# A change to a kernel

A Trainium2 kernel in raw Bass. Each change is traced through the code before it is run; then its result is given, and at the end why.

## The inputs

From the reference program:

~~~python
kernel_name = 'mk_hybrid_d1_jaxref_r8_3cb341'
~~~

The reference program's inputs, by name, type and shape:

~~~text
L0_attn_a_x: float32 [2, 1024, 128]
L0_attn_a_W_q: float32 [1024, 128]
L0_attn_a_W_k: float32 [1024, 128]
L0_attn_a_W_v: float32 [1024, 128]
L0_attn_a_W_o: float32 [128, 1024]
L0_attn_b_W_Iq: float32 [128, 128]
L0_attn_b_W_Ik: float32 [128, 128]
L0_attn_b_W_Iw: float32 [4, 128]
L0_attn_b_gate_bias: float32 [4]
L0_attn_b_head_importance_bias: float32 [16]
L0_attn_b_W_q: float32 [128, 128]
L0_attn_b_W_k: float32 [128, 128]
L0_attn_b_W_v: float32 [128, 128]
L0_attn_b_W_gv: float32 [128, 128]
L0_attn_b_W_go: float32 [128, 128]
L0_attn_b_W_o: float32 [128, 128]
L0_ffn_router_w: float32 [8, 128]
L0_ffn_W1: float32 [8, 128, 512]
L0_ffn_b1: float32 [8, 512]
L0_ffn_W2: float32 [8, 512, 128]
L0_ffn_b2: float32 [8, 128]
~~~

## The kernel

This version passes the check below. Parts that the changes do not touch are left out, as marked.

~~~python
from contextlib import ExitStack
import concourse.bass as bass
import numpy as np
from concourse import mybir
F32 = mybir.dt.float32
BF16 = mybir.dt.bfloat16
I32 = mybir.dt.int32
ALU = mybir.AluOpType
ACT = mybir.ActivationFunctionType
AX_X = mybir.AxisListType.X
P = 128
BATCH, SEQ, D = 2, 1024, 128
TOKENS = BATCH * SEQ
TILES = TOKENS // P
QT = SEQ // P
GROUPS = TILES // 4
# ... lines 17 to 19 left out
HEADS, HD = 16, 8
IDX_HEADS, D_IDX = 4, 32
HPI = HEADS // IDX_HEADS
TOP_ROUNDS = 32 // 8
SINK = 4
ROPE_BASE = 1250
PAIRS = BATCH * IDX_HEADS
SPLITS = 6
Q_PART = [0, 1, 2, 0, 1, 0]
K_PART = [0, 0, 0, 1, 1, 2]
M_ROWS = 2
STACK = M_ROWS + SPLITS * HD
VW = HD + 1
MASKED = -1.0e30
TAKEN = -3.0e38
FUTURE = -2.0e38
FLOOR = -1.0e38
SINK_KEY = 3.0e38
EXPERTS, FF = 8, 512
FC = FF // P
CAP = 320
SLOTS = TOKENS + (EXPERTS - 1) * CAP
# ... lines 42 to 48 stand in the diff
    if w <= 256:
        n = 512 // w
        n = min(n, HPI)
        return [(h, n, 0, w) for h in range(0, HPI, n)]
    return [(h, 1, c, min(512, w - c)) for h in range(HPI) for c in range(0, w, 512)]
MX_BASE = [0]
KB_BASE = [0]
# ... lines 56 to 61 stand in the diff
ETILE = []
_n = 0
for _g in EGROUPS:
    ETILE.append(_n)
    _n += len(_g[2])
GTILES = _n
class Banks:
    def __init__(self, ready, freed):
        self.ready, self.freed = ready, freed
        self.index, self.engine, self.nth, self.count = {}, [], [], {"act": 0, "dve": 0}
    def add(self, key, engine):
        self.index[key] = len(self.engine)
# ... lines 74 to 85 left out
def hybrid_block(nc, x, Wq_a, Wk_a, Wv_a, Wo_a, W_Iq, W_Ik, gate_bias, W_q, W_k, W_v, W_gv, W_go, W_o,
                 router_w, W1, b1, W2, b2, rope_cos, rope_sin, out):
    with ExitStack() as ctx:
        def sb(name, shape, dt=F32):
            return ctx.enter_context(nc.sbuf_tensor(name, shape, dt))
        def sem(name):
            return ctx.enter_context(nc.semaphore(name))
        def dram(name, shape, dt=F32):
            return nc.dram_tensor(name, shape, dt, kind="Internal").ap()
        PS = ctx.enter_context(nc.psum_tensor("PS", [P, 8, 512], F32))
        ident = sb("ident", [P, P])
        ident_b = sb("ident_b", [P, P], BF16)
        ident4_b = sb("ident4_b", [P, HPI, P], BF16)
# ... lines 99 to 103 left out
        X = sb("X", [P, TILES, D])
        XN = sb("XN", [P, TILES, D])
        XNT = sb("XNT", [P, TOKENS])
# ... lines 107 to 117 left out
        b1T = sb("b1T", [P, EXPERTS * FC])
        b2r = sb("b2r", [1, EXPERTS * D])
        gbr = sb("gbr", [1, PAIRS])
        neg_gb = sb("neg_gb", [P, PAIRS])
        W1s = sb("W1s", [P, EXPERTS, FF])
# ... lines 123 to 129 stand in the diff
        XG = arena[:, 0:GTILES * D].rearrange("p (j d) -> p j d", d=D)
        XGT = [arena[:, 4736 + 512 * i:4736 + 512 * (i + 1)] for i in range(2)]
        H = [arena[:, 5760 + 2048 * i:5760 + 2048 * (i + 1)].rearrange("p (f n) -> p f n", f=FC) for i in range(2)]
# ... lines 133 to 150 stand in the diff
        SG = [sb(f"SG{i}", [P, D]) for i in range(2)]
        rcos = arena[:, 0:1024]
        rsin = arena[:, 1024:2048]
# ... lines 154 to 160 stand in the diff
        rden = sb("rden", [P, HPI])
        lg = sb("lg", [P, TILES, EXPERTS])
        r8a = sb("r8a", [P, TILES, EXPERTS])
        r8b = sb("r8b", [P, TILES, EXPERTS])
        ex = sb("ex", [P, TILES, EXPERTS])
# ... lines 166 to 177 left out
        x_loaded = sem("x_loaded")
        wa_loaded = [sem(f"wa_loaded{i}") for i in range(4)]
        small_loaded = sem("small_loaded")
        experts_loaded = sem("experts_loaded")
        consts_set = sem("consts_set")
        pool_step = sem("pool_step")
        arena_zeroed = sem("arena_zeroed")
        slots_zeroed = sem("slots_zeroed")
        ps_ready = sem("ps_ready")
        act_freed, dve_freed = sem("act_freed"), sem("dve_freed")
        var_ready, std_ready, xn_ready, xnT_ready = sem("var_ready"), sem("std_ready"), sem("xn_ready"), sem("xnT_ready")
        dve_step = sem("dve_step")
        prepared = sem("prepared")
        g_ready, u_ready, m_ready = sem("g_ready"), sem("u_ready"), sem("m_ready")
        logit_ready, exp_ready, onehot_ready, skey_ready, kr_ready, pos_ready = (
            sem("logit_ready"), sem("exp_ready"), sem("onehot_ready"), sem("skey_ready"), sem("kr_ready"), sem("pos_ready"))
        scattered = sem("scattered")
        group_loaded = [sem(f"group_loaded{g}") for g in range(len(EGROUPS))]
        xgT_ready, h_ready, y_ready, y_stored, gathered = (
            sem("xgT_ready"), sem("h_ready"), sem("y_ready"), sem("y_stored"), sem("gathered"))
        idx_ready, idx_stored = sem("idx_ready"), sem("idx_stored")
        rope_loaded, parts_ready = sem("rope_loaded"), sem("parts_ready")
# ... lines 200 to 206 stand in the diff
            sem("mx_ready"), sem("mx_read"), sem("mh_ready"), sem("mt_ready"), sem("mrow_ready"))
# ... lines 208 to 217 stand in the diff
        for k in PREP:
            bk.add(k, "act")
        def plan_xt(k):
            for g in range(GROUPS):
                bk.add(("xT", k, g), "act")
        def plan_residual(k):
            for g in range(GROUPS):
                bk.add(("res", k, g), "dve")
        def plan_ffn(f):
            bk.add(("logits", f), "dve")
            bk.add(("counts", f), "dve")
            for g in range(GROUPS):
# ... lines 230 to 251 left out
        for o in range(2):
            for c in range(GROUPS):
# ... lines 254 to 260 left out
        plan_residual(1)
        plan_xt(4)
        plan_ffn(1)
        Y_STORES = 16 * sum(1 + (rows[-1] < P) for _, _, rows in EGROUPS)
        LN_AT = {0: 0, 1: 1, 2: 2, 4: 3}
# ... lines 266 to 283 stand in the diff
                n, o, part, par = k
                if isinstance(n, int):
                    return parts_by_pair[n, o, part, :, par].rearrange("a d t -> d a t")
                return parts_by_pair[bass.ds(n, 1), o, part, :, par].rearrange("n a d t -> d (n a) t")
        class Idx:
            def __getitem__(self, k):
# ... lines 290 to 292 left out
                return idx_by_pair[o, bass.ds(n, 1)].rearrange("n d t -> (n d) t")
        part_n, idx_n = Parts(), Idx()
        parts_by_pair = dram("parts_by_pair", [PAIRS, 2, 3, 2, 2, HD, SEQ], BF16)
        idx_by_pair = dram("idx_by_pair", [2, PAIRS, D_IDX, SEQ])
        @block.sync
        def _(sp):
# ... lines 299 to 316 left out
            sp.dma_start(XS[0:whole * P, :].rearrange("(p j) d -> p (j d)", p=P),
                         arena[:, 8192:8192 + whole * D]).then_inc(slots_zeroed, 16)
            sp.dma_start(XS[whole * P:SLOTS, :], arena[0:SLOTS - whole * P, 8192:8192 + D]).then_inc(slots_zeroed, 16)
# ... lines 320 to 340 left out
            for o in range(2):
                sp.wait_ge(idx_ready, GROUPS * (o + 1))
# ... lines 343 to 345 left out
            for o in range(2):
                for c in range(GROUPS):
                    i = GROUPS * o + c
                    b, t0 = c // 2, (c % 2) * 512
                    sp.wait_ge(parts_ready, i + 1)
                    for a in range(3):
                        for hi in range(IDX_HEADS):
                            sp.dma_start(parts_by_pair[b * IDX_HEADS + hi, o, a].rearrange("a b d t -> (a b d) t")
                                         [:, t0:t0 + 512], parts[i % 2][32 * hi:32 * hi + 32, a, :]
                                         ).then_inc(parts_stored[i % 2], 16)
            for i in range(2):
                sp.wait_ge(parts_stored[i], 16 * 12 * GROUPS)
            sp.wait_ge(idx_stored, 16 * 4)
            sp.wait_ge(v_ready, TILES)
# ... lines 360 to 385 stand in the diff
                sp.wait_ge(res_ready, g + 1)
                sp.dma_start(ot[:, 4 * g:4 * g + 4, :], X[:, 4 * g:4 * g + 4, :]).then_inc(out_stored, 16)
            sp.wait_ge(out_stored, 16 * GROUPS)
        @block.gpsimd
        def _(pool):
            steps = [0]
            def step(ins):
                steps[0] += 1
                ins.then_inc(pool_step, 1)
            def settle():
                pool.wait_ge(pool_step, steps[0])
            step(pool.memset(ones[:, :], 1.0))
# ... lines 398 to 414 left out
            pool.sem_inc(consts_set, 1)
            pool.memset(arena[:, 8192:8192 + SLOTS // P * D], 0.0).then_inc(arena_zeroed, 1)
# ... lines 417 to 420 left out
            pool.sem_inc(consts_set, 1)
            def move_tokens(f):
# ... lines 423 to 425 left out
                for t in range(TILES):
                    pool.indirect_dma_start(out=XS[:, :], out_offset=bass.IndirectOffsetOnAxis(ap=pos[:, t:t + 1], axis=0),
                                            in_=XN[:, t, :], in_offset=None).then_inc(scattered, 16)
                pool.wait_ge(y_stored, Y_STORES * (f + 1))
                pool.wait_ge(scattered, 16 * TILES * (f + 1))
                for t in range(TILES):
                    pool.indirect_dma_start(out=XN[:, t, :], out_offset=None, in_=YS[:, :],
# ... lines 433 to 442 stand in the diff
                step(pool.memset(KS[s][0:M_ROWS, :, :], 1.0))
# ... lines 444 to 457 stand in the diff
                    pool.affine_select(out=kv[:, w - P:w], in_=kv[:, w - P:w], pattern=[[-1, P]], compare_op=ALU.is_ge,
                                       fill=FUTURE, base=0, channel_multiplier=1).then_inc(key_step, 1)
                    pool.wait_ge(key_step, 3 * j + 2)
                    pool.memset(kv[:, 0:SINK], SINK_KEY).then_inc(key_step, 1)
# ... lines 462 to 484 stand in the diff
                pool.wait_ge(iter_go, it + 1)
                pool.sem_inc(iter_seen, 1)
            move_tokens(1)
        @block.scalar
        def _(act):
            def copy_out(key, dst, src, done, func=ACT.Copy, **kw):
                act.activation(dst, src, func, **kw).then_inc(done, 1)
            for i in range(2):
                k = bk.read(act, f"wbT{i}")
                src = PS[:, k, :].rearrange("p (a d) -> p a d", d=P)
                act.copy(wbT[:, 4 * i:4 * i + 4, :], src).then_inc(prepared, 1)
                if i == 0:
                    for o in range(2):
                        pr = src[:, 2 + o, :].rearrange("p (c r) -> p c r", r=2)
                        dw = wswT[:, o, :].rearrange("p (c r) -> p c r", r=2)
                        act.copy(dw[:, :, 0], pr[:, :, 1]).then_inc(prepared, 1)
                        act.copy(dw[:, :, 1], pr[:, :, 0]).then_inc(prepared, 1)
# ... lines 502 to 504 left out
                act.sem_inc(act_freed, 1)
            k = bk.read(act, "small")
            act.copy(rwT[:, :], PS[:, k, 0:EXPERTS]).then_inc(prepared, 1)
            act.copy(b1T[:, :], PS[:, k, 64:64 + EXPERTS * FC]).then_inc(prepared, 1)
            act.mul(neg_gb[:, :], PS[:, k, 128:128 + PAIRS], -1.0).then_inc(prepared, 1)
            act.wait_ge(prepared, 9)
            act.sem_inc(act_freed, 1)
            for i in range(2):
                k = bk.read(act, f"woT{i}")
                act.copy(wo_t[:, 4 * i:4 * i + 4, :], PS[:, k, :].rearrange("p (a d) -> p a d", d=P)).then_inc(act_freed, 1)
            for j, name in enumerate(("AT", "C")):
                for i in range(4):
                    k = bk.read(act, f"{name}{i}")
                    act.copy(big[:, j, 512 * i:512 * i + 512], PS[:, k, :]).then_inc(act_freed, 1)
            def transposed(k):
                if k in (0, 1, 2, 4):
# ... lines 521 to 523 left out
                    act.activation(std[:, :], meanvar[:, :, 1], ACT.Sqrt, bias=eps[:, 0:1]).then_inc(std_ready, 1)
                if k == 3:
                    act.wait_ge(xn_ready, TILES * (k + 1))
                for g in range(GROUPS):
                    b = bk.read(act, ("xT", k, g))
                    act.copy(XNT[:, 512 * g:512 * g + 512], PS[:, b, :]).then_inc(act_freed, 1)
            transposed(0)
            for b in range(BATCH):
                k = bk.read(act, ("G", b))
                act.copy(G[:, b, :], PS[:, k, 0:P]).then_inc(act_freed, 1)
                for i in range(4):
# ... lines 535 to 537 left out
                    act.copy(big[:, 2, 512 * i:512 * i + 512], PS[:, k, :]).then_inc(act_freed, 1)
                k = bk.read(act, ("M", b))
                act.mul(M[:, b, :], PS[:, k, 0:P], DK_A ** -0.5).then_inc(act_freed, 1)
            def ffn(f):
                act.wait_ge(logit_ready, f + 1)
                act.activation(ex[:, :, :], r8a[:, :, :], ACT.Exp).then_inc(exp_ready, 1)
                if f == 0:
                    act.wait_ge(slots_zeroed, 32)
                for g in range(GROUPS):
                    k = bk.read(act, ("keyrow", f, g))
                    act.copy(KR[:, 512 * g:512 * g + 512], PS[:, k, :]).then_inc(act_freed, 1)
                for g, (e, s0, rows) in enumerate(EGROUPS):
                    n = sum(rows)
                    for c in range(1, FC, 2):
# ... lines 552 to 554 left out
                        act.activation(H[g % 2][:, c, 0:n], PS[:, k, 0:n], ACT.Relu,
                                       bias=b1T[:, FC * e + c:FC * e + c + 1]).then_inc(act_freed, 1)
# ... lines 557 to 560 left out
                    act.copy(XG[:, j:j + full, :], y[:, 0:full, :]).then_inc(h_ready, 1)
                    if rows[-1] < P:
                        act.copy(XG[0:rows[-1], j + full, :], y[0:rows[-1], full, :]).then_inc(h_ready, 1)
                    h_count[0] += 1 + (rows[-1] < P)
                    act.wait_ge(h_ready, h_count[0])
                    act.sem_inc(act_freed, 1)
                    act.sem_inc(y_ready, 1)
# ... lines 568 to 571 left out
            for o in range(2):
                for c in range(GROUPS):
                    k = bk.read(act, ("idx", o, c))
                    act.copy(big[:, o, 512 * c:512 * c + 512], PS[:, k, :]).then_inc(idx_ready, 1)
                    act.wait_ge(idx_ready, GROUPS * o + c + 1)
                    act.sem_inc(act_freed, 1)
            act.wait_ge(idx_stored, 64)
            for t in range(TILES):
                k = bk.read(act, ("vg", t))
                act.activation(GO[:, t, :], PS[:, k, 256:384], ACT.Sigmoid).then_inc(sg_ready, 1)
                if t >= 2:
# ... lines 583 to 628 stand in the diff
                act.wait_ge(key_ready, NU)
                act.wait_ge(ft_ready, NU)
                act.sem_inc(iter_done, 1)
                act.wait_ge(iter_go, it + 1)
                act.sem_inc(iter_seen, 1)
# ... lines 634 to 637 left out
        def _(pe):
            def mm(out_, lhsT, rhs, start=True, stop=True):
                return pe.matmul(out_, lhsT, rhs, start=start, stop=stop, skip_group_check=True)
# ... lines 641 to 650 left out
            mm(PS[:, k, 128:128 + PAIRS], ones[0:1, :], gbr[:, :]).then_inc(ps_ready, 1)
# ... lines 652 to 659 left out
            for name in ("AT", "C"):
                if name == "C":
                    pe.wait_ge(act_freed, bk.nth[bk.index["woT1"]])
                for i in range(4):
                    par, c0 = i // 2, 4 * (i % 2)
# ... lines 665 to 677 left out
            def after_act(key):
                pe.wait_ge(act_freed, bk.nth[bk.index[key]])
# ... lines 680 to 705 left out
            def ffn(f, k_ln):
# ... lines 707 to 713 left out
                mm(PS[:, k, 0:2 * P], ones[:, :], og[:, :, :, :].rearrange("p a t e -> p (a t e)")).then_inc(ps_ready, 1)
# ... lines 715 to 731 left out
                for g, (e, s0, rows) in enumerate(EGROUPS):
                    n = sum(rows)
                    after_dve(("gx", f, g))
                    for c in range(FC):
                        k = bk.fill(pe, ("h", f, g, c))
                        mm(PS[:, k, 0:n], W1s[:, e, P * c:P * c + P], XGT[g % 2][:, 0:n]).then_inc(ps_ready, 1)
# ... lines 738 to 751 left out
            for o in range(2):
                for c in range(GROUPS):
                    after_act(("xT", 2, c))
                    k = bk.fill(pe, ("idx", o, c))
                    mm(PS[:, k, :], wbT[:, o, :], XNT[:, 512 * c:512 * c + 512]).then_inc(ps_ready, 1)
            for o in range(2):
                for c in range(GROUPS):
                    for name, w in (("rope", wbT[:, 2 + o, :]), ("ropesw", wswT[:, o, :])):
                        k = bk.fill(pe, (name, o, c))
                        mm(PS[:, k, :], w, XNT[:, 512 * c:512 * c + 512]).then_inc(ps_ready, 1)
            for t in range(TILES):
                k = bk.fill(pe, ("vg", t))
# ... lines 764 to 774 stand in the diff
                    for c in range(0, w, 512):
# ... lines 776 to 850 stand in the diff
                pe.wait_ge(o_ready, NU)
                pe.sem_inc(iter_done, 1)
                pe.wait_ge(iter_go, it + 1)
                pe.sem_inc(iter_seen, 1)
            transposes(3)
            for g in range(GROUPS):
                after_act(("xT", 3, g))
                k = bk.fill(pe, ("res", 1, g))
                for a in range(4):
                    t = 4 * g + a
                    ins = mm(PS[:, k, P * a:P * a + P], XNT[:, P * t:P * t + P], wbT[:, 7, :])
# ... lines 862 to 865 left out
        def _(dve):
            steps = [0]
            def step(ins):
                steps[0] += 1
                ins.then_inc(dve_step, 1)
# ... lines 871 to 875 left out
            def layer_norm(k):
# ... lines 877 to 887 left out
                for t in range(TILES):
                    dve.tensor_scalar(XN[:, t, :], X[:, t, :], meanvar[:, t, 0:1], rstd[:, t:t + 1],
                                      ALU.subtract, ALU.mult).then_inc(xn_ready, 1)
            def residual(k):
# ... lines 892 to 895 left out
                dve.wait_ge(dve_freed, bk.nth[bk.index[("res", k, GROUPS - 1)]])
# ... lines 897 to 903 left out
            def ffn(f):
# ... lines 905 to 907 left out
                best, e_m8, prob, pw, rin, dropped, base, over = (r1[:, i, :] for i in range(8))
# ... lines 909 to 972 left out
                for g in range(GROUPS):
                    xs = X[:, 4 * g:4 * g + 4, :]
                    ins = dve.tensor_tensor(xs, xs, XN[:, 4 * g:4 * g + 4, :], ALU.add)
# ... lines 976 to 988 left out
            for o in range(2):
                for c in range(GROUPS):
# ... lines 991 to 993 left out
                    dve.tensor_tensor(rt[0], PS[:, k, :], rcos[:, cols], ALU.mult).then_inc(dve_freed, 1)
                    k = bk.read(dve, ("ropesw", o, c))
                    dve.tensor_tensor(rt[1], PS[:, k, :], rsin[:, cols], ALU.mult).then_inc(dve_freed, 1)
                    dve.wait_ge(dve_freed, bk.nth[bk.index[("ropesw", o, c)]])
                    do(dve.tensor_tensor(rt[0], rt[0], rt[1], ALU.add))
                    if i >= 2:
                        dve.wait_ge(parts_stored[i % 2], 16 * 12 * (i // 2))
                    pt = parts[i % 2]
                    do(dve.tensor_copy(pt[:, 0, :], rt[0]))
                    do(dve.tensor_tensor(rt[0], rt[0], pt[:, 0, :], ALU.subtract))
                    do(dve.tensor_copy(pt[:, 1, :], rt[0]))
                    dve.tensor_tensor(pt[:, 2, :], rt[0], pt[:, 1, :], ALU.subtract).then_inc(parts_ready, 1)
                    dve.wait_ge(parts_ready, i + 1)
            dve.wait_ge(consts_set, 2)
            for t in range(TILES):
                k = bk.read(dve, ("vg", t))
                dve.wait_ge(sg_ready, 2 * t + 2)
                b, kb = t // QT, t % QT
                dve.tensor_tensor(VALL[:, b * IDX_HEADS:(b + 1) * IDX_HEADS, kb, :, 0:HD],
                                  PS[:, k, 0:P].rearrange("p (n h d) -> p n h d", n=IDX_HEADS, h=HPI),
                                  SG[t % 2][:, :].rearrange("p (n h d) -> p n h d", n=IDX_HEADS, h=HPI),
# ... lines 1015 to 1076 stand in the diff
                dve.sem_inc(iter_seen, 1)
            dve.wait_ge(sg_ready, 2 * TILES)
            for t in range(TILES):
                b, kb = t // QT, t % QT
                dve.tensor_tensor(XN[:, t, :].rearrange("p (n c) -> p n c", n=IDX_HEADS),
                                  OALL[:, b * IDX_HEADS:(b + 1) * IDX_HEADS, kb, :],
                                  GO[:, t, :].rearrange("p (n c) -> p n c", n=IDX_HEADS), ALU.mult).then_inc(xn_ready, 1)
# ... lines 1084 to 1113 left out
~~~

## The check

Each version is built for the chip and then run in the instruction-level simulator with its race detector on. The run must end, and the outputs must be finite and agree with the reference within bounds. A version can fail by a data race, a semaphore race, a deadlock, NaN or inf, wrong values, a read of memory that it has not written, or a refusal by the build. The simulator fills memory that was never written with NaN and refuses most reads of bytes that still belong to an earlier tile.

## Change 1, to the kernel above

~~~diff
--- before.py
+++ after.py
@@ -42,7 +42,7 @@
 EROWS = 2 * P
 EREST = CAP - EROWS
 ORDER = [0, 2, 4, 6, 7, 5, 3, 1]
-UNITS = [(s, qt) for s in range(2) for qt in ORDER]
+UNITS = [(hi, qt) for hi in range(IDX_HEADS) for qt in ORDER]
 NU = len(UNITS)
 def max_items(qt):
     w = P * (qt + 1)
@@ -56,6 +56,11 @@
 for _s, _qt in UNITS:
     MX_BASE.append(MX_BASE[-1] + len(max_items(_qt)))
     KB_BASE.append(KB_BASE[-1] + _qt + 1)
+AHEAD = 2
+LAG_BIAS, LAG_MAX, LAG_PV, LAG_OUT = 1, 2, 3, 4
+SLOTS8 = 2 * TOP_ROUNDS
+def share(items, slots, r):
+    return items[len(items) * r // slots:len(items) * (r + 1) // slots] if r < slots else []
 EGROUPS = [(0, 512 * g, [P] * 4) for g in range(4)] + [
     (e, TOKENS + (e - 1) * CAP, [P, P, EREST]) for e in range(1, EXPERTS)]
 EGROUPS = EGROUPS[4:] + EGROUPS[:4]
@@ -123,7 +128,7 @@
         W2s = sb("W2s", [P, EXPERTS, FC, D])
         G = sb("G", [P, BATCH, P])
         M = sb("M", [P, BATCH, P])
-        arena = sb("arena", [P, 13952])
+        arena = sb("arena", [P, 14848])
         wa = [arena[:, 1024 * i:1024 * (i + 1)].rearrange("p (c d) -> p c d", d=P) for i in range(4)]
         wb = arena[:, 4096:5120].rearrange("p (c d) -> p c d", d=P)
         wo_t = arena[:, 5120:6144].rearrange("p (c d) -> p c d", d=P)
@@ -133,18 +138,18 @@
         KR = arena[:, 9856:9856 + 2048]
         junk = arena[:, 11904:11904 + 2048]
         EXPK = [arena[:, 1024 * i:1024 * (i + 1)] for i in range(2)]
-        KEY = [arena[:, 2048 + 1024 * i:2048 + 1024 * (i + 1)] for i in range(2)]
-        PROB = [arena[:, 4096 + 512 * i:4096 + 512 * (i + 1)] for i in range(3)]
-        BIAS = [arena[:, 5632 + 512 * i:5632 + 512 * (i + 1)].bitcast(BF16) for i in range(4)]
-        KS = [arena[:, 7680 + 1024 * i:7680 + 1024 * (i + 1)].bitcast(BF16)
+        KEY = [arena[:, 2048 + 1024 * i:2048 + 1024 * (i + 1)] for i in range(3)]
+        PROB = [arena[:, 5120 + 512 * i:5120 + 512 * (i + 1)] for i in range(3)]
+        BIAS = [arena[:, 6656 + 512 * i:6656 + 512 * (i + 1)].bitcast(BF16) for i in range(4)]
+        KS = [arena[:, 8704 + 1024 * i:8704 + 1024 * (i + 1)].bitcast(BF16)
               .rearrange("p (a n) -> p a n", a=2) for i in range(2)]
-        QS = [arena[:, 9728 + 2048 * i:9728 + 2048 * (i + 1)].bitcast(BF16)
-              .rearrange("p (a b n) -> p a b n", a=2, b=2) for i in range(2)]
+        QSw = [arena[:, 10752 + 2048 * i:10752 + 2048 * (i + 1)] for i in range(2)]
+        QS = [v.bitcast(BF16).rearrange("p (a b n) -> p a b n", a=2, b=2) for v in QSw]
         IQ = [big[0:D_IDX, 1, 1024 * i:1024 * (i + 1)] for i in range(2)]
         IK = [big[0:D_IDX, 2, 1024 * i:1024 * (i + 1)] for i in range(2)]
-        OT = [sb(f"OT{i}", [HPI * VW, 512]) for i in range(2)]
+        OT = [sb(f"OT{i}", [P, P]) for i in range(2)]
         VA = [sb(f"VA{i}", [P, QT * HPI * VW]) for i in range(2)]
-        OST = [sb(f"OST{i}", [P, QT, HPI * HD]) for i in range(2)]
+        OST = [sb(f"OST{i}", [P, QT, HPI * HD]) for i in range(IDX_HEADS)]
         VALL = sb("VALL", [P, PAIRS, QT, HPI, VW])
         OALL = XNT[:, :].rearrange("p (n t c) -> p n t c", n=PAIRS, t=QT)
         GO = big[:, 0, :].rearrange("p (t d) -> p t d", d=D)
@@ -154,7 +159,7 @@
         rt = [arena[:, 2048 + 512 * i:2048 + 512 * (i + 1)] for i in range(4)]
         parts = [arena[:, 4096 + 768 * i:4096 + 768 * (i + 1)].bitcast(BF16)
                  .rearrange("p (a n) -> p a n", a=3) for i in range(2)]
-        top8 = [sb(f"top8_{i}", [P, 8]) for i in range(2)]
+        top8 = sb("top8", [P, 8])
         mx = sb("mx", [P, 2, HPI])
         negm = sb("negm", [P, HPI])
         mh = [sb(f"mh{i}", [P, 2, P], BF16) for i in range(2)]
@@ -200,7 +205,8 @@
         parts_stored = [sem(f"parts_stored{i}") for i in range(2)]
         sg_ready, v_ready = sem("sg_ready"), sem("v_ready")
         zero_rows_set, stack_ready = sem("zero_rows_set"), sem("stack_ready")
-        staged = [sem(f"staged{s}") for s in range(2)]
+        staged_idx = [sem(f"staged_idx{s}") for s in range(2)]
+        staged_qkv = [sem(f"staged_qkv{s}") for s in range(2)]
         ld_ready, expk_ready, nexp_ready, key_ready, top_step, bias_ready = (
             sem("ld_ready"), sem("expk_ready"), sem("nexp_ready"), sem("key_ready"), sem("top_step"), sem("bias_ready"))
         mx_ready, mx_read, mh_ready, mt_ready, mrow_ready = (
@@ -208,10 +214,11 @@
         key_step, bias_step, mx_step = sem("key_step"), sem("bias_step"), sem("mx_step")
         st_ready, prob_ready, pv_step, ot_ready, ft_ready, fin_step, o_ready = (
             sem("st_ready"), sem("prob_ready"), sem("pv_step"), sem("ot_ready"), sem("ft_ready"), sem("fin_step"), sem("o_ready"))
+        o_stored = sem("o_stored")
         LOOP_SEMS = [ld_ready, expk_ready, nexp_ready, key_ready, top_step, bias_ready, mx_ready, mx_read, mh_ready,
                      mt_ready, mrow_ready, key_step, bias_step, mx_step, st_ready, prob_ready, pv_step, ot_ready, ft_ready,
-                     fin_step, o_ready]
-        o_stored, iter_done, iter_seen, iter_go = sem("o_stored"), sem("iter_done"), sem("iter_seen"), sem("iter_go")
+                     fin_step, o_ready, o_stored]
+        iter_done, iter_seen, iter_go = sem("iter_done"), sem("iter_seen"), sem("iter_go")
         res_ready, out_stored = sem("res_ready"), sem("out_stored")
         bk = Banks(ps_ready, {"act": act_freed, "dve": dve_freed})
         PREP = ["wbT0", "wbT1", "small", "woT0", "woT1"] + [f"AT{i}" for i in range(4)] + [f"C{i}" for i in range(4)]
@@ -266,18 +273,18 @@
         block = ctx.enter_context(nc.Block())
         def stage_pair(sp, s, n):
             for o, dst in ((0, IQ[s]), (1, IK[s])):
-                sp.dma_start(dst, idx_n[o, n]).then_inc(staged[s], 16)
+                sp.dma_start(dst, idx_n[o, n]).then_inc(staged_idx[s], 16)
             for i in range(SPLITS):
                 for par in range(2):
                     r = 64 * par + M_ROWS + HD * i
-                    sp.dma_start(QS[s][r:r + HD, :, par, :], part_n[n, 0, Q_PART[i], par]).then_inc(staged[s], 16)
-                    sp.dma_start(KS[s][r:r + HD, :, :], part_n[n, 1, K_PART[i], par]).then_inc(staged[s], 16)
+                    sp.dma_start(QS[s][r:r + HD, :, par, :], part_n[n, 0, Q_PART[i], par]).then_inc(staged_qkv[s], 16)
+                    sp.dma_start(KS[s][r:r + HD, :, :], part_n[n, 1, K_PART[i], par]).then_inc(staged_qkv[s], 16)
             for par in range(2):
                 r = 64 * par
-                sp.dma_start(QS[s][r:r + M_ROWS, :, par, :], QS[s][r:r + M_ROWS, :, 1 - par, :]).then_inc(staged[s], 16)
+                sp.dma_start(QS[s][r:r + M_ROWS, :, par, :], QS[s][r:r + M_ROWS, :, 1 - par, :]).then_inc(staged_qkv[s], 16)
             nv = QT * HPI * VW
-            sp.dma_start(VA[s][:, :], VALLf[:, bass.ds(nv * n, nv)]).then_inc(staged[s], 16)
-        STAGE_DMAS = 2 + 4 * SPLITS + 2 + 1
+            sp.dma_start(VA[s][:, :], VALLf[:, bass.ds(nv * n, nv)]).then_inc(staged_qkv[s], 16)
+        IDX_DMAS, QKV_DMAS = 2, 4 * SPLITS + 2 + 1
         VALLf = VALL[:, :, :, :, :].rearrange("p n t h v -> p (n t h v)")
         class Parts:
             def __getitem__(self, k):
@@ -360,26 +367,25 @@
             sp.wait_ge(stack_ready, 1)
             stage_pair(sp, 0, 0)
             def iteration(it, last):
-                stage_pair(sp, 1, 2 * it + 1)
-                if not last:
-                    sp.wait_ge(pv_step, KB_BASE[NU // 2])
-                    sp.wait_ge(ft_ready, NU // 2)
-                    stage_pair(sp, 0, 2 * it + 2)
-                for s in range(2):
-                    sp.wait_ge(o_ready, NU // 2 * (s + 1))
-                    n = 2 * it + s
-                    sp.dma_start(XNT[:, bass.ds(256 * n, 256)],
-                             OST[s][:, :, :].rearrange("p t c -> p (t c)")).then_inc(o_stored, 16)
+                n0 = IDX_HEADS * it
+                stage_pair(sp, 1, n0 + 1)
+                for hi in range(IDX_HEADS):
+                    if hi < 2 or (hi == 2 and not last):
+                        sp.wait_ge(pv_step, KB_BASE[QT * (hi + 1)] * HPI)
+                        stage_pair(sp, hi % 2, n0 + hi + 2)
+                for hi in range(IDX_HEADS):
+                    sp.wait_ge(o_ready, QT * (hi + 1))
+                    sp.dma_start(XNT[:, bass.ds(256 * (n0 + hi), 256)], OST[hi][:, :, :].rearrange("p t c -> p (t c)")
+                                 ).then_inc(o_stored, 16)
+                sp.wait_ge(o_stored, 16 * IDX_HEADS)
                 sp.wait_ge(iter_done, 4 * it + 4)
-                sp.sem_inc(iter_seen, 1)
-                sp.wait_ge(o_stored, 32 * it + 32)
                 sp.sem_inc(iter_seen, 1)
                 for s_ in LOOP_SEMS:
                     sp.sem_clear(s_)
                 sp.sem_inc(iter_go, 1)
-            with sp.Fori(0, PAIRS // 2 - 1) as it:
+            with sp.Fori(0, BATCH - 1) as it:
                 iteration(it, False)
-            iteration(PAIRS // 2 - 1, True)
+            iteration(BATCH - 1, True)
             ffn_io(1)
             ot = out.rearrange("b (t p) d -> p (b t) d", p=P)
             for g in range(GROUPS):
@@ -433,10 +439,8 @@
                                             in_offset=bass.IndirectOffsetOnAxis(ap=pos[:, t:t + 1], axis=0)
                                             ).then_inc(gathered, 16)
             move_tokens(0)
-            for i in range(2):
-                pool.wait_ge(parts_stored[i], 16 * 12 * GROUPS)
             for s in range(2):
-                step(pool.memset(arena[:, 9728 + 2048 * s:9728 + 2048 * (s + 1)], 0.0))
+                step(pool.memset(QSw[s], 0.0))
                 step(pool.memset(KS[s][:, :, :], 0.0))
             settle()
             for s in range(2):
@@ -444,14 +448,14 @@
                 step(pool.memset(KS[s][64:64 + M_ROWS, :, :], 1.0))
             settle()
             pool.sem_inc(stack_ready, 1)
-            with pool.Fori(0, PAIRS // 2) as it:
+            with pool.Fori(0, BATCH) as it:
                 def key(j):
-                    s, qt = UNITS[j]
+                    hi, qt = UNITS[j]
                     w = P * (qt + 1)
-                    kv = KEY[j % 2]
+                    kv = KEY[j % 3]
                     pool.wait_ge(nexp_ready, j + 1)
-                    if j >= 2:
-                        pool.wait_ge(bias_ready, j - 1)
+                    if j >= 3:
+                        pool.wait_ge(bias_ready, j - 2)
                     pool.tensor_scalar(kv[:, 0:w], EXPK[j % 2][:, 0:w], FLOOR, 1.0, ALU.max, ALU.subtract
                                        ).then_inc(key_step, 1)
                     pool.wait_ge(key_step, 3 * j + 1)
@@ -462,23 +466,23 @@
                     pool.wait_ge(key_step, 3 * j + 3)
                     pool.sem_inc(key_ready, 1)
                 def bias(j):
-                    s, qt = UNITS[j]
+                    hi, qt = UNITS[j]
                     w = P * (qt + 1)
                     pool.wait_ge(top_step, 2 * TOP_ROUNDS * (j + 1))
                     if j >= 4:
                         pool.wait_ge(st_ready, KB_BASE[j - 3])
-                    ins = pool.tensor_scalar(BIAS[j % 4][:, 0:w], KEY[j % 2][:, 0:w], TAKEN, MASKED, ALU.is_gt, ALU.mult)
+                    ins = pool.tensor_scalar(BIAS[j % 4][:, 0:w], KEY[j % 3][:, 0:w], TAKEN, MASKED, ALU.is_gt, ALU.mult)
                     if qt == 0:
                         ins.then_inc(bias_step, 1)
-                        pool.wait_ge(bias_step, 1 + s)
+                        pool.wait_ge(bias_step, 1 + hi)
                         ins = pool.affine_select(out=BIAS[j % 4][:, 0:P], in_=BIAS[j % 4][:, 0:P], pattern=[[-1, P]],
                                                  compare_op=ALU.is_ge, fill=MASKED, base=0, channel_multiplier=1)
                     ins.then_inc(bias_ready, 1)
-                key(0)
-                for j in range(NU):
-                    if j + 1 < NU:
-                        key(j + 1)
-                    bias(j)
+                for j in range(-AHEAD, NU + LAG_BIAS):
+                    if 0 <= j - LAG_BIAS:
+                        bias(j - LAG_BIAS)
+                    if j + AHEAD < NU:
+                        key(j + AHEAD)
                 pool.wait_ge(bias_ready, NU)
                 pool.wait_ge(st_ready, KB_BASE[NU])
                 pool.sem_inc(iter_done, 1)
@@ -583,46 +587,48 @@
                     act.wait_ge(v_ready, t - 1)
                 act.activation(SG[t % 2][:, :], PS[:, k, 128:256], ACT.Sigmoid).then_inc(sg_ready, 1)
             act.wait_ge(dve_freed, loop_free["dve"])
-            act.wait_ge(stack_ready, 1)
-            with act.Fori(0, PAIRS // 2) as it:
+            with act.Fori(0, BATCH) as it:
                 def expk(j):
-                    s, qt = UNITS[j]
+                    hi, qt = UNITS[j]
                     w = P * (qt + 1)
                     act.wait_ge(ld_ready, j + 1)
                     if j >= 2:
                         act.wait_ge(key_ready, j - 1)
                     act.activation(EXPK[j % 2][:, 0:w], PS[:, 0:2, :].rearrange("p a n -> p (a n)")[:, 0:w],
-                                   ACT.Exp, bias=neg_gb[:, bass.ds(2 * it + s, 1)], scale=-1.0).then_inc(expk_ready, 1)
+                                   ACT.Exp, bias=neg_gb[:, hi:hi + 1], scale=-1.0).then_inc(expk_ready, 1)
                     act.wait_ge(expk_ready, j + 1)
                     act.mul(EXPK[j % 2][:, 0:w], EXPK[j % 2][:, 0:w], -1.0).then_inc(nexp_ready, 1)
-                def probs(j):
-                    s, qt = UNITS[j]
-                    for kb in range(qt + 1):
-                        n = KB_BASE[j] + kb
-                        act.wait_ge(st_ready, n + 1)
-                        if n >= 3:
-                            act.wait_ge(pv_step, n - 2)
-                        act.activation(PROB[n % 3], PS[:, 4 + n % 2, :], ACT.Exp, scale=HD ** -0.5).then_inc(prob_ready, 1)
-                    act.wait_ge(pv_step, KB_BASE[j + 1])
+                def prob(j, kb):
+                    n = KB_BASE[j] + kb
+                    act.wait_ge(st_ready, n + 1)
+                    if n >= 3:
+                        act.wait_ge(pv_step, HPI * (n - 2))
+                    act.activation(PROB[n % 3], PS[:, 4 + n % 2, :], ACT.Exp, scale=HD ** -0.5).then_inc(prob_ready, 1)
+                def take_output(j):
+                    act.wait_ge(pv_step, HPI * KB_BASE[j + 1])
                     if j >= 2:
                         act.wait_ge(ft_ready, j - 1)
-                    act.copy(OT[j % 2][:, :], PS[0:HPI * VW, 6, :]).then_inc(ot_ready, 1)
+                    act.copy(OT[j % 2][:, :], PS[:, 6, 0:P]).then_inc(ot_ready, 1)
                 def mrows(j):
-                    s, qt = UNITS[j]
+                    hi, qt = UNITS[j]
                     act.wait_ge(mt_ready, j + 1)
                     mt = PS[:, 7, 0:P].bitcast(BF16).rearrange("p (a q) -> p a q", a=2)
                     for par in range(2):
                         r = 64 * par
-                        act.copy(QS[s][r:r + M_ROWS, :, par, qt * P:(qt + 1) * P], mt[r:r + M_ROWS, :, :]
+                        act.copy(QS[hi % 2][r:r + M_ROWS, :, par, qt * P:(qt + 1) * P], mt[r:r + M_ROWS, :, :]
                                  ).then_inc(mrow_ready, 1)
-                expk(0)
-                for j in range(NU + 2):
-                    if j + 1 < NU:
-                        expk(j + 1)
-                    if 2 <= j:
-                        probs(j - 2)
-                    if 1 <= j <= NU:
-                        mrows(j - 1)
+                for j in range(-AHEAD, NU + LAG_PV):
+                    u = j - LAG_PV
+                    for r in range(SLOTS8):
+                        if u >= 0:
+                            for kb in share(range(UNITS[u][1] + 1), SLOTS8, r):
+                                prob(u, kb)
+                        if r == 4 and j + AHEAD < NU:
+                            expk(j + AHEAD)
+                    if u >= 0:
+                        take_output(u)
+                    if 0 <= j - LAG_MAX < NU:
+                        mrows(j - LAG_MAX)
                 act.wait_ge(ot_ready, NU)
                 act.wait_ge(mrow_ready, 2 * NU)
                 act.wait_ge(prob_ready, KB_BASE[NU])
@@ -764,11 +770,16 @@
                 mm(PS[:, k, 0:384], XNT[:, P * t:P * t + P], wbT[:, 4:7, :]).then_inc(ps_ready, 1)
             pe.wait_ge(act_freed, loop_free["act"])
             pe.wait_ge(dve_freed, loop_free["dve"])
-            with pe.Fori(0, PAIRS // 2) as it:
+            pe.wait_ge(stack_ready, 1)
+            mm(PS[:, 6, 0:P], mh[0][:, 0, :], mh[0][:, 1, :])
+            with pe.Fori(0, BATCH) as it:
+                def loads(hi):
+                    return 2 * it + (hi // 2 + 1)
                 def indexer(j):
-                    s, qt = UNITS[j]
-                    if j in (0, NU // 2):
-                        pe.wait_ge(staged[s], 16 * STAGE_DMAS * it + 16 * STAGE_DMAS)
+                    hi, qt = UNITS[j]
+                    s = hi % 2
+                    if j % QT == 0:
+                        pe.wait_ge(staged_idx[s], 16 * IDX_DMAS * loads(hi))
                     if j >= 1:
                         pe.wait_ge(expk_ready, j)
                     w = P * (qt + 1)
@@ -776,75 +787,79 @@
                         n = min(512, w - c)
                         ins = mm(PS[:, c // 512, 0:n], IQ[s][:, qt * P:(qt + 1) * P], IK[s][:, c:c + n])
                     ins.then_inc(ld_ready, 1)
-                def maximum(j):
-                    s, qt = UNITS[j]
-                    pe.wait_ge(bias_ready, j + 1)
+                def maximum(j, i, h0, nh, c, w):
+                    hi, qt = UNITS[j]
                     q0 = qt * P
-                    for i, (h0, nh, c, w) in enumerate(max_items(qt)):
-                        n = MX_BASE[j] + i
-                        if n >= 2:
-                            pe.wait_ge(mx_read, n - 1)
-                        for h in range(h0, h0 + nh):
-                            o_ = PS[:, 2 + n % 2, (h - h0) * w:(h - h0 + 1) * w]
-                            mm(o_, ident_b[:, :], BIAS[j % 4][:, c:c + w], True, False)
-                            ins = mm(o_, QS[s][:, h // 2, h % 2, q0:q0 + P], KS[s][:, h // 2, c:c + w], False, True)
-                        ins.then_inc(mx_ready, 1)
+                    n = MX_BASE[j] + i
+                    if i == 0:
+                        pe.wait_ge(bias_ready, j + 1)
+                        if j % QT == 0:
+                            pe.wait_ge(staged_qkv[hi % 2], 16 * QKV_DMAS * loads(hi))
+                    if n >= 2:
+                        pe.wait_ge(mx_read, n - 1)
+                    for h in range(h0, h0 + nh):
+                        o_ = PS[:, 2 + n % 2, (h - h0) * w:(h - h0 + 1) * w]
+                        mm(o_, ident_b[:, :], BIAS[j % 4][:, c:c + w], True, False)
+                        ins = mm(o_, QS[hi % 2][:, h // 2, h % 2, q0:q0 + P], KS[hi % 2][:, h // 2, c:c + w], False, True)
+                    ins.then_inc(mx_ready, 1)
                 def max_rows(j):
                     pe.wait_ge(mh_ready, 2 * (j + 1))
-                    if j >= 1:
-                        pe.wait_ge(mrow_ready, 2 * j)
                     if j >= 2:
                         pe.wait_ge(o_ready, j - 1)
                     mt = PS[:, 7, 0:P].bitcast(BF16).rearrange("p (a q) -> p a q", a=2)
                     for a in range(2):
                         ins = pe.transpose(mt[:, a, :], mh[j % 2][:, a, :], ident_b[:, :])
                     ins.then_inc(mt_ready, 1)
-                def attend(j):
-                    s, qt = UNITS[j]
+                def scores(j, kb):
+                    hi, qt = UNITS[j]
                     q0 = qt * P
-                    pe.wait_ge(mrow_ready, 2 * (j + 1))
-                    if j >= 1:
+                    if kb == 0:
+                        pe.wait_ge(mrow_ready, 2 * (j + 1))
+                    n = KB_BASE[j] + kb
+                    if n >= 2:
+                        pe.wait_ge(prob_ready, n - 1)
+                    bank = 4 + n % 2
+                    mm(PS[:, bank, :], BIAS[j % 4][:, kb * P:(kb + 1) * P],
+                       ident4_b[:, :, :].rearrange("p a q -> p (a q)"), True, False)
+                    for a in range(2):
+                        ins = mm(PS[:, bank, 256 * a:256 * a + 256], KS[hi % 2][:, a, kb * P:(kb + 1) * P],
+                                 QS[hi % 2][:, a, :, q0:q0 + P], False, True)
+                    ins.then_inc(st_ready, 1)
+                def values(j, kb):
+                    hi, qt = UNITS[j]
+                    n = KB_BASE[j] + kb
+                    if kb == 0 and j >= 1:
                         pe.wait_ge(ot_ready, j)
-                    def scores(kb):
-                        n = KB_BASE[j] + kb
-                        if n >= 2:
-                            pe.wait_ge(prob_ready, n - 1)
-                        bank = 4 + n % 2
-                        mm(PS[:, bank, :], BIAS[j % 4][:, kb * P:(kb + 1) * P],
-                           ident4_b[:, :, :].rearrange("p a q -> p (a q)"), True, False)
-                        for a in range(2):
-                            ins = mm(PS[:, bank, 256 * a:256 * a + 256], KS[s][:, a, kb * P:(kb + 1) * P],
-                                     QS[s][:, a, :, q0:q0 + P], False, True)
-                        ins.then_inc(st_ready, 1)
-                    scores(0)
-                    for kb in range(qt + 1):
-                        if kb < qt:
-                            scores(kb + 1)
-                        n = KB_BASE[j] + kb
-                        pe.wait_ge(prob_ready, n + 1)
-                        mm(PS[0:HPI * VW, 6, :], VA[s][:, kb * HPI * VW:(kb + 1) * HPI * VW], PROB[n % 3],
+                    pe.wait_ge(prob_ready, n + 1)
+                    for h in range(HPI):
+                        v0 = (kb * HPI + h) * VW
+                        mm(PS[32 * h:32 * h + VW, 6, 0:P], VA[hi % 2][:, v0:v0 + VW], PROB[n % 3][:, P * h:P * h + P],
                            kb == 0, kb == qt).then_inc(pv_step, 1)
                 def finish(j):
                     pe.wait_ge(ot_ready, j + 1)
                     pe.wait_ge(mrow_ready, 2 * min(j + 2, NU))
                     if j >= 1:
                         pe.wait_ge(o_ready, j)
-                    for h in range(HPI):
-                        ins = pe.transpose(PS[:, 7, 128 + HPI * VW * h:128 + HPI * VW * (h + 1)],
-                                           OT[j % 2][:, P * h:P * h + P], ident[0:HPI * VW, 0:HPI * VW])
-                    ins.then_inc(ft_ready, 1)
-                indexer(0)
-                for j in range(NU + 2):
-                    if j + 1 < NU:
-                        indexer(j + 1)
-                    if 1 <= j <= NU:
-                        maximum(j - 1)
-                    if 2 <= j:
-                        attend(j - 2)
-                    if 1 <= j <= NU:
-                        max_rows(j - 1)
-                    if 2 <= j:
-                        finish(j - 2)
+                    pe.transpose(PS[:, 7, 128:256], OT[j % 2][:, :], ident[:, :]).then_inc(ft_ready, 1)
+                for j in range(-AHEAD, NU + LAG_OUT):
+                    if 0 <= j - LAG_OUT:
+                        finish(j - LAG_OUT)
+                    m, u = j - LAG_MAX, j - LAG_PV
+                    items = list(enumerate(max_items(UNITS[m][1]))) if 0 <= m < NU else []
+                    blocks = range(UNITS[u][1] + 1) if 0 <= u < NU else range(0)
+                    for r in range(SLOTS8):
+                        for i, item in share(items, 5, r):
+                            maximum(m, i, *item)
+                        for kb in share(blocks, SLOTS8, r):
+                            scores(u, kb)
+                            if kb:
+                                values(u, kb - 1)
+                        if r == 3 and j + AHEAD < NU:
+                            indexer(j + AHEAD)
+                    if blocks:
+                        values(u, blocks[-1])
+                    if items:
+                        max_rows(m)
                 pe.wait_ge(ft_ready, NU)
                 pe.wait_ge(expk_ready, NU)
                 pe.wait_ge(mx_read, MX_BASE[NU])
@@ -1015,62 +1030,71 @@
                                   ALU.mult).then_inc(v_ready, 1)
                 dve.wait_ge(v_ready, t + 1)
                 dve.sem_inc(dve_freed, 1)
-            with dve.Fori(0, PAIRS // 2) as it:
-                def top(j):
-                    s, qt = UNITS[j]
-                    w = P * (qt + 1)
-                    kv = KEY[j % 2][:, 0:w]
-                    dve.wait_ge(key_ready, j + 1)
-                    for r in range(TOP_ROUNDS):
-                        n = 2 * TOP_ROUNDS * j + 2 * r
-                        if n:
-                            dve.wait_ge(top_step, n)
-                        dve.max(top8[0][:, :], kv).then_inc(top_step, 1)
-                        dve.wait_ge(top_step, n + 1)
-                        dve.match_replace(kv, top8[0][:, :], kv, TAKEN).then_inc(top_step, 1)
-                def maxima(j):
-                    s, qt = UNITS[j]
-                    n0 = MX_BASE[j]
-                    items = max_items(qt)
-                    if j >= 1:
+            with dve.Fori(0, BATCH) as it:
+                def top(j, r):
+                    hi, qt = UNITS[j]
+                    kv = KEY[j % 3][:, 0:P * (qt + 1)]
+                    if r == 0:
+                        dve.wait_ge(key_ready, j + 1)
+                    n = 2 * TOP_ROUNDS * j + r
+                    if n:
+                        dve.wait_ge(top_step, n)
+                    if r % 2 == 0:
+                        dve.max(top8[:, :], kv).then_inc(top_step, 1)
+                    else:
+                        dve.match_replace(kv, top8[:, :], kv, TAKEN).then_inc(top_step, 1)
+                def row_max(j, i, h0, nh, c, w):
+                    n = MX_BASE[j] + i
+                    dve.wait_ge(mx_ready, n + 1)
+                    if i == 0 and j >= 1:
                         dve.wait_ge(mx_step, 3 * j)
-                    for i, (h0, nh, c, w) in enumerate(items):
-                        dve.wait_ge(mx_ready, n0 + i + 1)
-                        dve.tensor_reduce(mx[:, c // 512, h0:h0 + nh],
-                                          PS[:, 2 + (n0 + i) % 2, 0:nh * w].rearrange("p (h k) -> p h k", h=nh),
-                                          AX_X, ALU.max, negate=True).then_inc(mx_read, 1)
-                    dve.wait_ge(mx_read, n0 + len(items))
-                    if P * (qt + 1) > 512:
-                        dve.tensor_tensor(negm[:, :], mx[:, 0, :], mx[:, 1, :], ALU.min).then_inc(mx_step, 1)
-                    else:
-                        dve.tensor_copy(negm[:, :], mx[:, 0, :]).then_inc(mx_step, 1)
-                    dve.wait_ge(mx_step, 3 * j + 1)
+                    dve.tensor_reduce(mx[:, c // 512, h0:h0 + nh],
+                                      PS[:, 2 + n % 2, 0:nh * w].rearrange("p (h k) -> p h k", h=nh),
+                                      AX_X, ALU.max, negate=True).then_inc(mx_read, 1)
+                def max_parts(j, part):
                     hl = mh[j % 2][:, :, :].rearrange("p a (b c) -> p a b c", b=2)
                     nm = negm[:, :].rearrange("p (a b) -> p a b", a=2)
-                    if j >= 2:
-                        dve.wait_ge(mt_ready, j - 1)
-                    dve.tensor_copy(hl[:, :, :, 0], nm).then_inc(mx_step, 1)
-                    dve.wait_ge(mx_step, 3 * j + 2)
-                    dve.tensor_tensor(hl[:, :, :, 1], nm, hl[:, :, :, 0], ALU.subtract).then_inc(mx_step, 1)
-                    dve.wait_ge(mx_step, 3 * j + 3)
-                    dve.sem_inc(mh_ready, 2)
-                def outputs(j):
-                    s, qt = UNITS[j]
-                    dve.wait_ge(ft_ready, j + 1)
-                    ft = PS[:, 7, 128:128 + HPI * (HPI * VW + VW)].rearrange("p (h c) -> p h c", h=HPI)
-                    dve.reciprocal(rden[:, :], ft[:, :, HD]).then_inc(fin_step, 1)
-                    dve.wait_ge(fin_step, j + 1)
-                    dve.tensor_tensor(OST[s][:, qt, :].rearrange("p (h d) -> p h d", h=HPI), ft[:, :, 0:HD],
-                                      rden[:, :].unsqueeze(2).to_broadcast([P, HPI, HD]), ALU.mult).then_inc(o_ready, 1)
-                for j in range(NU + 2):
-                    if j < NU:
-                        top(j)
-                    if 1 <= j <= NU:
-                        maxima(j - 1)
-                    if 2 <= j:
-                        outputs(j - 2)
-                        if j - 2 < NU - 1:
-                            dve.wait_ge(o_ready, j - 1)
+                    if part == 0:
+                        dve.wait_ge(mx_read, MX_BASE[j + 1])
+                        if P * (UNITS[j][1] + 1) > 512:
+                            ins = dve.tensor_tensor(negm[:, :], mx[:, 0, :], mx[:, 1, :], ALU.min)
+                        else:
+                            ins = dve.tensor_copy(negm[:, :], mx[:, 0, :])
+                        ins.then_inc(mx_step, 1)
+                        return
+                    dve.wait_ge(mx_step, 3 * j + part)
+                    if part == 1:
+                        if j >= 2:
+                            dve.wait_ge(mt_ready, j - 1)
+                        dve.tensor_copy(hl[:, :, :, 0], nm).then_inc(mx_step, 1)
+                    else:
+                        dve.tensor_tensor(hl[:, :, :, 1], nm, hl[:, :, :, 0], ALU.subtract).then_inc(mx_step, 1)
+                        dve.wait_ge(mx_step, 3 * j + 3)
+                        dve.sem_inc(mh_ready, 2)
+                def outputs(j, part):
+                    hi, qt = UNITS[j]
+                    ft = PS[:, 7, 128:256].rearrange("p (h c) -> p h c", h=HPI)
+                    if part == 0:
+                        dve.wait_ge(ft_ready, j + 1)
+                        if j:
+                            dve.wait_ge(o_ready, j)
+                        dve.reciprocal(rden[:, :], ft[:, :, HD]).then_inc(fin_step, 1)
+                    else:
+                        dve.wait_ge(fin_step, j + 1)
+                        dve.tensor_tensor(OST[hi][:, qt, :].rearrange("p (h d) -> p h d", h=HPI), ft[:, :, 0:HD],
+                                          rden[:, :].unsqueeze(2).to_broadcast([P, HPI, HD]), ALU.mult).then_inc(o_ready, 1)
+                for j in range(NU + LAG_OUT):
+                    m = j - LAG_MAX
+                    items = list(enumerate(max_items(UNITS[m][1]))) if 0 <= m < NU else []
+                    for r in range(SLOTS8):
+                        if j < NU:
+                            top(j, r)
+                        if r in (1, 2) and j >= LAG_OUT:
+                            outputs(j - LAG_OUT, r - 1)
+                        for i, item in share(items, 5, r):
+                            row_max(m, i, *item)
+                        if r >= 5 and items:
+                            max_parts(m, r - 5)
                 dve.wait_ge(o_ready, NU)
                 dve.sem_inc(iter_done, 1)
                 dve.wait_ge(iter_go, it + 1)
~~~

### Trace

1. Hunks in order.
- UNITS becomes 4 heads by 8 query tiles, so NU = 32 and each loop runs over BATCH.
- AHEAD, the LAGs, SLOTS8 = 8 and `share` are new.
- The arena grows to 14848 words. KEY has 3 slots, and PROB, BIAS, KS and QS move.
- OT is [128,128], OST has 4 slots and top8 is single.
- `staged` splits into `staged_idx` and `staged_qkv`. `o_stored` joins LOOP_SEMS.
- SP staging and the output copy are rewritten. Pool drops its `parts_stored` wait.
- The Pool, ACT, PE and DVE loops are re-pipelined. PV uses four 32-partition strips of bank 6, with one seed matmul before the loop.

2. Arena.
- EXPK 0–2048, KEY 2048–5120, PROB 5120–6656, BIAS 6656–8704, KS 8704–10752, QSw 10752–14848. There is no overlap, and the end equals the new size.
- Per-partition bytes: arena +3584, OT −3072, OST +2048, top8 −32, net +2528. The total cannot be formed; growth is small.

3. Is the removed Pool wait on `parts_stored` needed?
- Pool now zeroes 8704–14848 while rope still uses rcos/rsin 0–2048, rt 2048–4096 and parts 4096–5632. These are disjoint.
- H, KR and junk, earlier users of the zeroed range, belong to ffn(0), and `move_tokens(0)` waits for y_stored and scattered first.
- KEY[2] and PROB[0] do lie on parts. Their first writes follow ld_ready, which follows the PE wait on staged_idx, issued by SP after `parts_stored`. Ordered.

4. Staging counts.
- SP stages slot 0 before the loop, slot 1 at the start, then at hi=0 slot 0, hi=1 slot 1, and hi=2 slot 0 if not last.
- PE needs `2*it + hi//2 + 1` loads. Slot 0: 1, 2, then 3 and 4 at it=1. Slot 1: 1, 2, then 3 and 4. All match.
- idx adds 32 per load and qkv 16·27. The lines give 24 + 2 + 1 = 27.
- Reuse waits for `pv_step >= KB_BASE[QT*(hi+1)]*HPI`: 144, 288, 432. All reads of that pair by earlier PE matmuls are then over, since the Trainium skill's TensorE page has matmuls completing in program order. ACT's M rows were awaited by scores.
- No later load can feed an earlier wait, because it is issued only after that pair is consumed.

5. Pool.
- Trips: j=−2 key(0); −1 key(1); 0 key(2); 1 bias(0), key(3), which waits bias_ready 1; last, j=32, bias(31).
- key(j) overwrites KEY[j%3], last used by bias(j−3) and top(j−3). `wait_ge(bias_ready, j - 2)` covers both.
- bias(j) on slot j%4 waits st_ready KB_BASE[j−3], so scores(j−4) are done. qt=0 comes first in each head, so `1 + hi` is right.

6. ACT buffers. expk(j) waits key_ready j−1, freeing EXPK. prob n waits pv_step 4(n−2), so values n−3 are finished. take_output waits for all 4·KB_BASE[j+1] increments and for ft_ready j−1 to free OT. Column `neg_gb[:, hi]` replaces 2·it+s. gbr is PAIRS wide, its load is left out, and a per-head bias repeated over batch makes them equal.

7. DVE. top(j,r) waits 8j+r before each max or match_replace, so the single top8 is safe. Items number 1, 2, 4 or 8 and are shared over r=0..4, with max_parts at 5, 6, 7. Part 0 waits mx_read MX_BASE[j+1]; the others wait 3j+1, 3j+2 and 3j+3. mh reuse waits mt_ready j−1. outputs(j) waits o_ready j before rewriting rden. Same-engine reads after writes are all awaited.

8. Bank 7 holds mt (columns 0–127) and ft (128–255). The Trainium skill's PSUM page counts reads against reads as collisions, so all users must be exclusive.
- max_rows lost `wait_ge(mrow_ready, 2*j)`. Does ACT still read mt(m−1)? At the same PE trip scores(m−1, 0) is issued earlier and waits mrow_ready 2m. Example m=1, trip 3: scores(0) waits 2. Covered.
- Its o_ready m−1 puts outputs(m−2) before it, and finish(m−2) opens that same trip.
- finish(f) follows max_rows(f+1) of the previous trip and waits mrow_ready 2(f+2), capped at 64, plus o_ready f. ACT is idle on the bank while DVE reads ft.

9. Bank 6. Output strips start at 0, 32, 64 and 96 with M=9, legal column positions. Each strip has its own quadrant, so `kb == 0` clears only its own bits. K is 128 and N is 128.
- ACT copies all 128 partitions, so who writes rows 9–31 of each strip? The pre-loop `mm(PS[:, 6, 0:P], mh[0]...)` writes every partition, and M=9 matmuls leave the other data alone.
- mh's fill is in left-out lines. DVE writes only columns 0, 1, 64 and 65, and only after the seed, so the seed needs an earlier fill; zeros suffice, because the transpose keeps the unused rows in unused columns.
- The seed follows stack_ready and both loop_free waits, and DVE first writes mh after mx_ready from later PE work.
- values(j,0) waits ot_ready j, so no write meets ACT's read.
- Transposed, head h lies at 32h. `ft[:, :, HD]` is the denominator at 32h+8. Correct.

10. Other banks. 0/1: indexer waits expk_ready j. 2/3: mx_read n−1. 4/5: prob_ready n−1. All release the previous occupant.

11. Deadlock, middle trip j=10.
- PE: finish(6), maximum(8), scores and values(7), indexer(12) at slot 3, max_rows(8).
- ACT: prob(7), expk(12) at slot 4, take_output(7), mrows(8).
- DVE: top(10), outputs(6) at slots 1–2, row_max(8).
- Pool: bias(9), key(12).
- finish(6) needs take_output(6), mrows(7) and outputs(5), all from trip 9. scores(7) needs mrows(7), trip 9. maximum(8) needs bias(8), trip 9, fed by top(8), trip 8.
- Before expk(12), ACT needs prob blocks through slot 4. PE issues indexer after slot 3, and its values waits ask only for earlier prob blocks.
- max_rows(8) needs mh(8) and outputs(6). DVE reaches both without anything later from PE.
- expk(12) needs key(10), Pool trip 8.
- Tail: PE trip 35 does finish(31), DVE trip 35 outputs(31), ACT trip 34 take_output(31). No cycle.

12. Clears. Each LOOP_SEM's last value is awaited before iter_done: pv_step and mt_ready by ACT, mx_ready by DVE, top_step by Pool, o_stored 64 by SP. SP clears only after four iter_done increments, and the engines wait for iter_go. The dropped extra iter_seen increment meets no printed wait. OALL reads after the loop follow iter_go, which follows the o_stored wait.

13. Weighing. No fault was found. The riskiest new access is ACT's full-partition read of bank 6, closed by the seed matmul before the loop; next is max_rows without its mrow wait, closed by the wait in `scores` at kb == 0. Remaining doubt lies in the unseen mh fill, the bias load and the SBUF total. The forecast is that the version passes.

Verdict before the run: it passes the check (chance of passing: 87 in 100).

### Result

The version passed the check.

## Why change 1 passed

A near version failed with a data race:

~~~text
RaceCondition: Single-core race (core 0)
WRITE(arena) without proper synchronization with prior op READ(arena) which is PE instruction #511, but this WRITE is only synchronized with PE instructions through #510. The current op is SDMA packets on HWDGE queue of SP (qSPDynamicHW) engines 0,1,2,3,4,5,6,7 (#163 on engine 0).
Prior Instruction I-3354 :  PE Matmult wait:S[stack_ready]>=1 out=[dt.float32@PS_set+3072:[[4096, 128], [1, 128]]] in=[dt.float32@ident_set:[[128, 128], [1, 128]], dt.float32@arena_set+10752:[[14848, 128], [1, 128]]] start_tensor_calc=True stop_tensor_calc=True tile_size=(128, 128) tile_position=(0, 0) 
[cut]
~~~

From that version to this one:

~~~diff
--- before.py
+++ after.py
@@ -772,5 +772,5 @@
             pe.wait_ge(dve_freed, loop_free["dve"])
             pe.wait_ge(stack_ready, 1)
-            mm(PS[:, 6, 0:P], QSw[0][:, 0:P], ident[:, :])
+            mm(PS[:, 6, 0:P], mh[0][:, 0, :], mh[0][:, 1, :])
             with pe.Fori(0, BATCH) as it:
                 def loads(hi):
~~~

The most delicate new access is the seed matmul, which fills all 128 partitions of bank 6 before ACT's `PS[:, 6, 0:P]` copy reads the rows between the 9-row strips.

Its operands decide the case. In the near version it read `QSw[0][:, 0:P]`; the message shows PE reading `arena_set+10752` after `wait:S[stack_ready]>=1`. SP waits on that same semaphore and then runs `stage_pair(sp, 0, 0)`, whose DMAs write `QS[0]`, the bf16 view of those bytes. One increment released reader and writer together, and nothing ordered the write after the read. The writing DMA is likely one of the 8-row `QS[0]` loads; its destination is not printed.

The passing line reads `mh[0][:, 0, :]` and `mh[0][:, 1, :]`, which no DMA stages. DVE's first in-loop write to `mh[0]`, in `max_parts`, follows `mx_ready`, raised by a PE matmul issued after the seed. The Trainium skill's TensorE page says matmuls start and complete in program order, so the seed has finished. The rule comes from the message: an overwrite must be synchronized with the earlier read. A shared start signal does not do that.

On a chip. No chip run of this version is shown, and a pass in the simulator leaves that open.

The trace in hindsight. The forecast was right. Step 9 decided it: it asked who fills rows 9–31 of each strip and closed the seed's own read with "DVE first writes mh after mx_ready from later PE work". Step 9 rested on an unprinted fill of `mh`, step 6 on the unprinted bias load, step 3 partly on unprinted uses of the old arena regions, and step 2 left the space total open. The pass settles these for the simulator and the build. The step did not consider that SP is released by the same `stack_ready`, which is what broke the near version.

To carry over. When a new instruction reads a buffer only to obtain finite data, find the next writer of those bytes and the wait that holds it behind the read; two queues released by one semaphore are not ordered with each other.
